# A change to a kernel

A Trainium2 kernel in raw Bass. Each change is traced through the code before it is run; then its result is given, and at the end why.

## The inputs

From the reference program:

~~~python
kernel_name = 'mk_gnn_ffn_d2_gnn_r32_20dd61'
~~~

The reference program's inputs, by name, type and shape:

~~~text
x: float32 [3125, 256]
src: int32 [53125]
dst: int32 [53125]
edge_attr_4: float32 [53125, 4]
edge_attr_8: float32 [53125, 8]
node_vec1: float32 [3125, 1]
L0_gnn_eps: float32 [1]
L0_gnn_W1: float32 [256, 512]
L0_gnn_b1: float32 [512]
L0_gnn_W2: float32 [512, 256]
L0_gnn_b2: float32 [256]
L0_gnn_gamma: float32 [256]
L0_gnn_beta: float32 [256]
L0_ffn_gate_w: float32 [256, 16]
L0_ffn_gate_b: float32 [16]
L0_ffn_w1: float32 [16, 256, 512]
L0_ffn_b1: float32 [16, 512]
L0_ffn_w2: float32 [16, 512, 256]
L0_ffn_b2: float32 [16, 256]
L0_ffn_gamma: float32 [256]
L0_ffn_beta: float32 [256]
L1_gnn_sc_w0: float32 [64, 64]
L1_gnn_sc_w1: float32 [64, 64]
L1_gnn_lin1_w0: float32 [64, 64]
L1_gnn_lin1_w1: float32 [64, 64]
L1_gnn_fc_w1: float32 [8, 64]
L1_gnn_fc_w2: float32 [64, 256]
L1_gnn_lin2_w00: float32 [64, 64]
L1_gnn_lin2_w01: float32 [64, 64]
L1_gnn_lin2_w10: float32 [64, 64]
L1_gnn_lin2_w11: float32 [64, 64]
L1_ffn_W1: float32 [256, 1024]
L1_ffn_b1: float32 [1024]
L1_ffn_Wg: float32 [1024, 8]
L1_ffn_bg: float32 [8]
L1_ffn_Wd: float32 [8, 1024, 256]
L1_ffn_bd: float32 [8, 256]
~~~

## The kernel

This version passes the check below. Parts that the changes do not touch are left out, as marked.

~~~python
from contextlib import ExitStack
import math
import concourse.bass as bass
from concourse import mybir
N, D = 3125, 256
E = 53125
P = 125
T = N // P
G = 5
NG = T // G
W = G * P
CUTS = [(0, 313), (313, W)]
# ... lines 13 to 15 left out
REC = 16
# ... lines 17 to 19 left out
SLOTS = 8
NEB = -(-NEB // SLOTS) * SLOTS
TOK = 128
# ... lines 23 to 26 left out
MUL = 64
INV_MUL = 1.0 / math.sqrt(MUL)
SILU_NORM = 1.679
# ... lines 30 to 37 left out
class Phase:
# ... lines 39 to 51 left out
    def sb(self, name, shape, dt=F32):
        return self.ctx.enter_context(self.nc.sbuf_tensor(f"{self.name}_{name}", shape, dt))
    def ps(self, name, shape, dt=F32):
        return self.ctx.enter_context(self.nc.psum_tensor(f"{self.name}_ps_{name}", shape, dt))
    def sem(self, name):
        self.taken.append(self.nc.alloc_semaphore(f"{self.name}_{name}"))
        return self.taken[-1]
    def sems(self, name, n):
        return [self.sem(f"{name}{j}") for j in range(n)]
def load_inputs(nc, k):
    with Phase(nc, "load") as ph:
# ... lines 63 to 65 left out
        loaded, zeroed, made = ph.sem("loaded"), ph.sem("zeroed"), ph.sem("made")
# ... lines 67 to 123 left out
def pass_on(eng, gate):
    eng.sem_inc(gate, 1)
# ... lines 126 to 131 left out
        self.out_done, self.gate = ph.sem("ln_out_done"), ph.sem("ln_gate")
# ... lines 133 to 172 left out
        def sb(name, shape, dt=F32):
            return held.enter_context(nc.sbuf_tensor(f"edges_{name}", shape, dt))
        e = Kept()
        e.rec = sb("rec", [128, EC, REC])
        e.onehot = sb("onehot", [128, ER, T, EG], BF16)
# ... lines 178 to 271 left out
def place_edges(nc, k, e):
    BG = T * EG
    with Phase(nc, "place") as ph:
# ... lines 275 to 287 left out
        rank_ready, rank_read, staged = ph.sem("rank_ready"), ph.sem("rank_read"), ph.sem("staged")
        scattered = ph.sems("scattered", G)
        tail_made, stored, tail_stored, gate = ph.sem("tail_made"), ph.sem("stored"), ph.sem("tail_stored"), ph.sem("gate")
# ... lines 291 to 385 left out
def row(buf, at, lo=0, hi=None, parts=P):
    return buf[0:parts, ds(at, 1), lo:hi].rearrange("p o d -> p (o d)")
def sum_neighbours(nc, k):
    with Phase(nc, "sum") as ph:
        rec = [ph.sb(f"rec{s}", [128, 2, REC]) for s in range(SLOTS)]
        got = [[ph.sb(f"got{s}{u}", [128, D]) for u in range(2)] for s in range(SLOTS)]
        onehot = [ph.sb(f"onehot{s}", [128, 2, P]) for s in range(SLOTS)]
        ps_sum = [ph.ps(f"sum{s}", [128, D]) for s in range(SLOTS)]
        rec_in, got_in = ph.sems("rec_in", SLOTS), ph.sems("got_in", SLOTS)
        summed, added = ph.sem("summed"), ph.sem("added")
        masked, gate = ph.sem("masked"), ph.sem("gate")
        block = ph.ctx.enter_context(nc.Block())
        @block.sync
        def _(sp):
            sp.sem_inc(summed, SLOTS)
            with sp.Fori(0, NEB // SLOTS) as i:
                for s in range(SLOTS):
                    n = i * SLOTS + s
                    start = sp.value_load(k.block_start[0:1, ds(n, 1)], min_val=0, max_val=E)
                    sp.wait_ge(summed, n + 1)
# ... lines 406 to 409 left out
        def _(pool):
            with pool.Fori(0, NEB // SLOTS) as i:
                for s in range(SLOTS):
                    pool.wait_ge(rec_in[s], i * 16 + 16)
                    pass_on(pool, gate)
                    for u in range(2):
                        pool.indirect_dma_start(
                            got[s][u][:, :], None, k.xn_dram,
                            bass.IndirectOffsetOnAxis(ap=rec[s][:, u, SRC:SRC + 1].bitcast(U32), axis=0)).then_inc(got_in[s], 16)
        @block.tensor
        def _(pe):
            with pe.Fori(0, NEB // SLOTS) as i:
                for s in range(SLOTS):
                    n = i * SLOTS + s
                    pe.wait_ge(added, n + 1)
                    pe.wait_ge(masked, n * 2 + 2)
# ... lines 426 to 428 left out
                    last.then_inc(summed, 1)
        @block.vector
        def _(dve):
            dve.memset(k.agg[:, :, 0:D], 0.0).then_inc(added, SLOTS)
            def add_sum(n, s):
                tile = dve.value_load(k.block_tile[0:1, ds(n, 1)], min_val=0, max_val=T - 1)
                dve.wait_ge(summed, n + 1 + SLOTS)
                dve.wait_ge(added, n + SLOTS)
                dve.tensor_tensor(row(k.agg, tile, 0, D), ps_sum[s][0:P, :], row(k.agg, tile, 0, D), ALU.add)\
                   .then_inc(added, 1)
            def turn(i, first=False):
                for s in range(SLOTS):
                    n = i * SLOTS + s
                    dve.wait_ge(rec_in[s], i * 16 + 16)
                    for u in range(2):
                        dve.tensor_scalar(onehot[s][:, u, :], k.iota[:, 0:P], k.block_node[:, ds(n, 1)],
                                          rec[s][:, u, DST:DST + 1], ALU.add, ALU.is_equal).then_inc(masked, 1)
# ... lines 446 to 451 left out
def gin_mlp(nc, k):
    HID = 512
    HC = HID // 128
    with Phase(nc, "gin") as ph:
# ... lines 456 to 458 left out
        hid = ph.sb("hid", [128, HC, W])
# ... lines 460 to 462 left out
        scale, shift = ph.sb("scale", [128, 2]), ph.sb("shift", [128, 2])
# ... lines 464 to 466 left out
        w_in = ph.sem("w_in")
        h_made, turned, kept = ph.sem("h_made"), ph.sem("turned"), ph.sem("kept")
        hid_sum, hid_made, out_sum, out_made = ph.sem("hid_sum"), ph.sem("hid_made"), ph.sem("out_sum"), ph.sem("out_made")
        step, bn_std = ph.sem("step"), ph.sem("bn_std")
        bn_made, bn_turned, x_made, gate = ph.sem("bn_made"), ph.sem("bn_turned"), ph.sem("x_made"), ph.sem("gate")
        block = ph.ctx.enter_context(nc.Block())
        @block.sync
        def _(sp):
            sp.dma_start(w1[:, :, :], k.L0_gnn_W1.rearrange("(c p) h -> p c h", p=128)).then_inc(w_in, 16)
            sp.dma_start(w2[:, :, :], k.L0_gnn_W2.rearrange("(c p) h -> p c h", p=128)).then_inc(w_in, 16)
        @block.vector
        def _(dve):
            dve.sem_inc(turned, G)
            with dve.Fori(0, NG) as i:
                for j in range(G):
                    dve.wait_ge(turned, i * G + j + 1)
                    pass_on(dve, gate)
                    dve.scalar_tensor_tensor(h[0:P, j, :], row(k.xn_sb, i * G + j), k.eps[0:P, 0:1], row(k.agg, i * G + j, 0, D),
                                             ALU.mult, ALU.add).then_inc(h_made, 1)
# ... lines 486 to 504 left out
            with dve.Fori(0, NG) as i:
                for m in range(2):
                    dve.wait_ge(bn_turned, i * G + 1)
                    pass_on(dve, gate)
                    dve.tensor_scalar(bn[:, m, :], h2[:, m, ds(i, 1), :].rearrange("p o w -> p (o w)"), scale[:, m:m + 1],
                                      shift[:, m:m + 1], ALU.mult, ALU.add).then_inc(bn_made, 1)
                for j in range(G):
                    dve.wait_ge(bn_turned, i * G + j + 2)
                    pass_on(dve, gate)
                    dve.tensor_tensor(row(k.x_sb, i * G + j), ps_t[j % 2][0:P, :, :].rearrange("p m w -> p (m w)"),
                                      row(k.x_sb, i * G + j), ALU.add).then_inc(x_made, 1)
        @block.scalar
        def _(act):
            with act.Fori(0, NG) as i:
                for j in range(G):
                    act.wait_ge(turned, i * G + j + 1 + G)
                    act.wait_ge(hid_sum, i * 2 * HC + 1)
                    pass_on(act, gate)
                    act.activation(h_t[:, :, j * P:(j + 1) * P], ps_t[j % 2][:, :, 0:P], ACT.Copy).then_inc(kept, 1)
                for c, (a, b) in enumerate(CUTS):
                    for m in range(HC):
                        act.wait_ge(hid_sum, i * 2 * HC + c * HC + m + 2)
                        act.wait_ge(out_sum, i * 4 + 1)
                        pass_on(act, gate)
                        act.activation(hid[:, m, a:b], ps_h[(c * HC + m) % 4][:, 0:b - a], ACT.Relu,
                                       bias=k.cols[:, GNN_B1 + m:GNN_B1 + m + 1]).then_inc(hid_made, 1)
# ... lines 531 to 539 left out
        def _(pe):
            pe.wait_ge(w_in, 32)
            pe.sem_inc(hid_sum, 1)
            pe.sem_inc(out_sum, 1)
            pe.sem_inc(bn_turned, 1)
            pe.sem_inc(kept, 2)
            pe.sem_inc(x_made, 2)
            with pe.Fori(0, NG) as i:
                for j in range(G):
                    pe.wait_ge(h_made, i * G + j + 1)
                    pe.wait_ge(kept, i * G + j + 1)
                    for m in range(2):
                        last = pe.transpose(ps_t[j % 2][:, m, 0:P], h[0:P, j, m * 128:(m + 1) * 128], k.ident[0:P, 0:P])
                    last.then_inc(turned, 1)
                pe.wait_ge(kept, i * G + G + 2)
                for c, (a, b) in enumerate(CUTS):
                    for m in range(HC):
                        n = c * HC + m
                        if c:
                            pe.wait_ge(hid_made, i * 2 * HC + n - 3)
# ... lines 560 to 562 left out
                        last.then_inc(hid_sum, 1)
                for c, (a, b) in enumerate(CUTS):
                    for m in range(2):
                        pe.wait_ge(hid_made, i * 2 * HC + 2 * HC)
                        for q in range(HC):
                            last = pe.matmul(ps_h[2 * c + m][:, 0:b - a], w2[:, q, m * 128:(m + 1) * 128], hid[:, q, a:b],
                                             start=(q == 0), stop=(q == HC - 1))
                        last.then_inc(out_sum, 1)
                pe.wait_ge(out_made, i * 4 + 4)
            with pe.Fori(0, NG) as i:
                pe.wait_ge(bn_made, i * 2 + 2)
                for j in range(G):
                    pe.wait_ge(x_made, i * G + j + 1)
                    for m in range(2):
                        last = pe.transpose(ps_t[j % 2][0:P, m, :], bn[:, m, j * P:(j + 1) * P], k.ident[:, :])
                    last.then_inc(bn_turned, 1)
class Experts:
    def __init__(self, nc, ctx, name, n, picks, hid, own_w1):
# ... lines 581 to 587 stand in the diff
        self.prob = sb("prob", [128, self.cols])
        self.slot_i = sb("slot_i", [128, self.cols], I32)
        self.block_expert = sb("block_expert", [128, self.blocks], I32)
        self.rows = nc.dram_tensor(f"{name}_rows", [self.blocks * TOK, D], F32, kind="Internal").ap()
        self.results = nc.dram_tensor(f"{name}_results", [self.blocks * TOK, D], F32, kind="Internal").ap()
def pick_slots(nc, k, m):
    n, cols = m.n, m.cols
    width = n * cols
    cuts = [(a, min(a + 400, width)) for a in range(0, width, 400)]
    chunks = [(c, min(128, width - c)) for c in range(0, width, 128)]
    with Phase(nc, f"{m.name}_slots") as ph:
        totals = ph.sb("totals", [128, len(chunks)])
        totals_b = ph.sb("totals_b", [128, len(chunks), 128])
        base, rank = ph.sb("base", [128, n, cols]), ph.sb("rank", [128, n, cols])
        start_e, count_e = ph.sb("start_e", [128, n + 1]), ph.sb("count_e", [128, n])
        blk_n, blk_end = ph.sb("blk_n", [128, n]), ph.sb("blk_end", [128, 2, n])
        pad = ph.sb("pad", [128, n])
        cmp, blk_f = ph.sb("cmp", [128, m.blocks, n]), ph.sb("blk_f", [128, m.blocks])
        slot_f = ph.sb("slot_f", [128, cols])
        zeros = ph.sb("zeros", [128, 4, D])
        ps_tot = ph.ps("tot", [128, len(chunks)])
        ps_base = [ph.ps(f"base{c}", [128, 400]) for c in range(len(cuts))]
        ps_rank = [ph.ps(f"rank{c}", [128, 400]) for c in range(len(cuts))]
# ... lines 611 to 613 left out
        flat = m.onehot[:, :, :].rearrange("p e c -> p (e c)")
# ... lines 615 to 618 left out
        def _(sp):
            sp.wait_ge(zero_made, 1)
            for at in range(0, m.blocks, 4):
                c = min(4, m.blocks - at)
                sp.dma_start(m.rows[at * TOK:(at + c) * TOK, :].rearrange("(p c) d -> p c d", c=c),
                             zeros[:, 0:c, :]).then_inc(zero_stored, 16)
            sp.wait_ge(zero_stored, 16 * -(-m.blocks // 4))
        @block.tensor
        def _(pe):
            for c, (at, w) in enumerate(chunks):
                last = pe.matmul(ps_tot[0:w, c:c + 1], flat[0:P, at:at + w], k.ones[0:P, 0:1], start=True, stop=True)
            last.then_inc(tot_ready, 1)
            for c, (a, b) in enumerate(cuts):
# ... lines 632 to 640 left out
        def _(dve):
# ... lines 642 to 647 left out
            for c, (at, w) in enumerate(chunks):
                chain(dve.tensor_copy(totals[0:w, c:c + 1], ps_tot[0:w, c:c + 1]))
                dve.tensor_copy(totals_b[0:w, c, :], totals[0:w, c:c + 1].to_broadcast([w, 128])).then_inc(totb_ready, 1)
# ... lines 651 to 681 left out
def send_rows(nc, k, m):
    with Phase(nc, f"{m.name}_send") as ph:
        row_st, idx_st = ph.sb("row_st", [128, G, D]), ph.sb("idx_st", [128, G, m.picks], I32)
        staged, gate = ph.sem("staged"), ph.sem("gate")
# ... lines 686 to 688 left out
        def _(dve):
            def stage(i, first=False):
                for j in range(G):
# ... lines 692 to 694 left out
                    dve.tensor_copy(row_st[0:P, j, :], row(k.xn_sb, i * G + j)).then_inc(staged, 1)
                    dve.tensor_copy(idx_st[0:P, j, :], m.slot_i[0:P, ds((i * G + j) * m.picks, m.picks)]).then_inc(staged, 1)
# ... lines 697 to 700 left out
        def _(pool):
            with pool.Fori(0, NG) as i:
                for j in range(G):
                    pool.wait_ge(staged, i * 2 * G + 2 * j + 2)
# ... lines 705 to 710 left out
def run_experts(nc, k, m, w1_dram, w2_dram, bias_row, function):
    HC = m.hid // 128
    S = 4
    with Phase(nc, f"{m.name}_run") as ph:
# ... lines 715 to 719 left out
        hid = [ph.sb(f"hid{b}", [128, HC, TOK]) for b in range(2)]
# ... lines 721 to 726 left out
        turned, kept, hid_sum, hid_made, res_sum, res_made = (
            ph.sem(x) for x in ("turned", "kept", "hid_sum", "hid_made", "res_sum", "res_made"))
        gate = ph.sem("gate")
# ... lines 730 to 752 left out
        def _(pe):
# ... lines 754 to 757 left out
            def hidden(n, i, s, b, banks_used=True):
                pe.wait_ge(kept, n + 1)
# ... lines 760 to 845 left out
def route_first(nc, k, m):
    with Phase(nc, "route0") as ph:
# ... lines 848 to 855 left out
        w_in, turned, kept, logit_sum = ph.sem("w_in"), ph.sem("turned"), ph.sem("kept"), ph.sem("logit_sum")
        spread, step, diff_made, ratio_made = ph.sem("spread"), ph.sem("step"), ph.sem("diff_made"), ph.sem("ratio_made")
        gate = ph.sem("gate")
        block = ph.ctx.enter_context(nc.Block())
        STEPS = 2 + 2 * G + 5
# ... lines 861 to 864 left out
        def _(dve):
            with dve.Fori(0, NG) as i:
                at = [i * STEPS]
# ... lines 868 to 919 left out
def combine(nc, k, m, bias_dram, norm):
    K = m.picks
    with Phase(nc, f"{m.name}_combine") as ph:
# ... lines 923 to 925 left out
        got = ph.sb("got", [128, G, K, D])
# ... lines 927 to 935 left out
        bias_sum, z_made, zn_made, stored, gate = (ph.sem(x) for x in ("bias_sum", "z_made", "zn_made", "stored", "gate"))
# ... lines 937 to 956 left out
        def _(dve):
            with dve.Fori(0, NG) as i:
                for j in range(G):
                    dve.tensor_copy(idx_st[0:P, j, :], m.slot_i[0:P, ds((i * G + j) * K, K)]).then_inc(idx_made, 1)
                for j in range(G):
                    cols = ds((i * G + j) * K, K)
                    dve.tensor_tensor(mix[0:P, j, :, :], m.onehot[0:P, :, cols],
                                      m.prob[0:P, cols].unsqueeze(1).to_broadcast([P, m.n, K]), ALU.mult).then_inc(mix_made, 1)
# ... lines 965 to 996 left out
        def _(act):
            with act.Fori(0, NG) as i:
                for j in range(G):
                    act.wait_ge(mix_turned, i * G + j + 1)
                    pass_on(act, gate)
                    act.activation(mix_t[:, j, :], ps_m[j % 2][0:m.n, 0:P], ACT.Copy).then_inc(mix_kept, 1)
# ... lines 1003 to 1005 left out
        def _(pe):
            pe.wait_ge(bias_in, 16)
            pe.sem_inc(mix_kept, 2)
            def tiles(i, first=False):
                for j in range(G):
                    pe.wait_ge(mixed, i * G + j + 1)
                    pe.wait_ge(mix_kept, i * G + j + 1)
                    pe.transpose(ps_m[j % 2][0:m.n, 0:P], mix_w[0:P, j, :], k.ident[0:P, 0:P]).then_inc(mix_turned, 1)
# ... lines 1014 to 1023 left out
def edge_table(nc, k):
    with Phase(nc, "table") as ph:
        ln = LayerNorm(ph)
        raw = ph.sb("raw", [128, 2, 2, 128])
# ... lines 1028 to 1033 left out
        raw_zero, raw_in, w_made = ph.sem("raw_zero"), ph.sem("raw_in"), ph.sem("w_made")
        apart, turned, kept, made, y_made, added = (ph.sem(x) for x in ("apart", "turned", "kept", "made", "y_made", "added"))
        stored, gate = ph.sem("stored"), ph.sem("gate")
        block = ph.ctx.enter_context(nc.Block())
        @block.gpsimd
        def _(pool):
            pool.memset(raw[:, :, :, :], 0.0).then_inc(raw_zero, 1)
        @block.sync
        def _(sp):
            sp.wait_ge(raw_zero, 1)
            for which, (w0, w1) in enumerate([(k.L1_gnn_lin1_w0, k.L1_gnn_lin1_w1), (k.L1_gnn_sc_w0, k.L1_gnn_sc_w1)]):
                sp.dma_start(raw[0:MUL, which, 0, 0:MUL], w0).then_inc(raw_in, 16)
                sp.dma_start(raw[MUL:128, which, 0, MUL:128], w1).then_inc(raw_in, 16)
                sp.dma_start(raw[0:MUL, which, 1, 0:MUL], w1).then_inc(raw_in, 16)
                sp.dma_start(raw[MUL:128, which, 1, MUL:128], w1).then_inc(raw_in, 16)
# ... lines 1049 to 1055 left out
        def _(dve):
            dve.wait_ge(raw_in, 128)
            dve.tensor_scalar(w[:, 0, :, :], raw[:, 0, :, :], INV_MUL, None, ALU.mult).then_inc(w_made, 1)
            dve.tensor_scalar(w[:, 1, :, :], raw[:, 1, :, :], INV_MUL * C_S, None, ALU.mult).then_inc(w_made, 1)
            with dve.Fori(0, NG) as i:
                ln_vector(dve, ln, i, lambda j: row(k.x_sb, i * G + j), lambda j: xs[0:P, j, :])
                for j in range(G):
                    dve.wait_ge(made, i * G + j + 1)
                    pass_on(dve, gate)
                    x, a = row(k.x_sb, i * G + j), k.node_a[0:P, ds(i * G + j, 1)]
                    dve.scalar_tensor_tensor(x[:, 0:MUL], ps_s[j % 2][0:P, 0:MUL], a, x[:, 0:MUL], ALU.mult, ALU.add).then_inc(added, 1)
                    dve.scalar_tensor_tensor(vectors_apart(x), ps_s[j % 2][0:P, MUL:D].rearrange("p (c u) -> p c u", c=3), a,
                                             vectors_apart(x), ALU.mult, ALU.add).then_inc(added, 1)
        @block.scalar
        def _(act):
            def tiles(i, first=False):
                ln_scalar(act, k, ln, i)
                for j in range(G):
                    act.wait_ge(ln.out_done, i * G + j + 1)
                    act.activation(xq[0:P, j, 0:MUL], xs[0:P, j, 0:MUL], ACT.Copy).then_inc(apart, 1)
                    act.activation(xq[0:P, j, MUL:D].rearrange("p (c u) -> p c u", c=3), vectors_apart(xs[0:P, j, :]), ACT.Copy)\
                       .then_inc(apart, 1)
                for j in range(G):
                    act.wait_ge(turned, i * G + j + 1)
                    act.activation(x_t[:, j, :, :], ps_t[j % 2][:, :, 0:P], ACT.Copy).then_inc(kept, 1)
                for j in range(G):
                    act.wait_ge(made, i * G + j + 1)
                    if not first:
                        act.wait_ge(stored, i * 16)
                    pass_on(act, gate)
                    act.activation(y[0:P, j, :], ps_y[j % 2][0:P, :], ACT.Copy, scale=k.node_a[0:P, ds(i * G + j, 1)])\
# ... lines 1087 to 1091 left out
        def _(pe):
            pe.wait_ge(w_made, 2)
            pe.sem_inc(kept, 2)
            def tiles(i, first=False):
                for j in range(G):
                    pe.wait_ge(apart, (i * G + j) * 2 + 2)
                    pe.wait_ge(kept, i * G + j + 1)
                    for q in range(2):
                        last = pe.transpose(ps_t[j % 2][:, q, 0:P], xq[0:P, j, q * 128:(q + 1) * 128], k.ident[0:P, 0:P])
                    last.then_inc(turned, 1)
                for j in range(G):
                    pe.wait_ge(kept, i * G + j + 3)
                    if not first or j >= 2:
                        pe.wait_ge(y_made, i * G + j - 1)
                        pe.wait_ge(added, (i * G + j - 1) * 2)
                    for which, ps in enumerate((ps_y, ps_s)):
                        for q in range(2):
                            last = pe.matmul(ps[j % 2][0:P, q * 128:(q + 1) * 128], x_t[:, j, q, :], w[:, which, q, :],
                                             start=True, stop=True)
                    last.then_inc(made, 1)
            tiles(0, first=True)
            with pe.Fori(1, NG) as i:
# ... lines 1114 to 1146 stand in the diff
                    start = sp.value_load(k.block_start[0:1, ds(n, 1)], min_val=0, max_val=E)
                    if not first:
                        sp.wait_ge(summed, n - SLOTS + 1)
                        pass_on(sp, gate)
                    sp.dma_start(rec[s][:, :, :], k.recs[ds(start, EB), :].rearrange("(p u) w -> p u w", u=2))\
                      .then_inc(rec_in[s], 16)
            turn(0, first=True)
            with sp.Fori(1, turns) as i:
                turn(i)
        @block.gpsimd
        def _(pool):
            with pool.Fori(0, turns) as i:
                for s in range(SLOTS):
                    pool.wait_ge(rec_in[s], i * 16 + 16)
                    pass_on(pool, gate)
                    for u in range(2):
                        pool.indirect_dma_start(
                            got[s][:, u, :, :].rearrange("p k v -> p (k v)"), None, k.y_dram,
# ... lines 1165 to 1182 stand in the diff
                    n, b = i * SLOTS + s, s % 2
# ... lines 1184 to 1198 stand in the diff
                        add_up(n - 2, b)
            turn(0, first=True)
            with pe.Fori(1, turns) as i:
                turn(i)
            pe.wait_ge(msg_made, NEB - 2)
            weigh(NEB - 1, 1)
            pe.wait_ge(added, NEB - 3)
            add_up(NEB - 2, 0)
            pe.wait_ge(added, NEB - 2)
            add_up(NEB - 1, 1)
        @block.scalar
        def _(act):
            def turn(i, first=False):
                for s in range(SLOTS):
                    n, b = i * SLOTS + s, s % 2
# ... lines 1214 to 1245 stand in the diff
                    dve.wait_ge(rec_in[s], i * 16 + 16)
                    if not first or s >= 2:
                        dve.wait_ge(summed, n - 1)
                    for u in range(2):
                        dve.tensor_scalar(onehot[b][:, u, :], k.iota[:, 0:P], k.block_node[:, ds(n, 1)],
                                          rec[s][:, u, DST:DST + 1], ALU.add, ALU.is_equal).then_inc(masked, 1)
# ... lines 1252 to 1271 stand in the diff
            with dve.Fori(1, turns) as i:
                turn(i)
            add_sum(NEB - 1, 1)
# ... lines 1275 to 1296 stand in the diff
                for j in range(G):
                    dve.wait_ge(turned, i * G + j + 1)
                    pass_on(dve, gate)
                    dve.tensor_copy(tile[0:P, j, :, :].rearrange("p k v -> p (k v)"), row(k.agg, i * G + j)).then_inc(staged, 1)
                for j in range(G):
                    dve.wait_ge(made, i * G + j + 1)
                    pass_on(dve, gate)
                    x, a = row(k.x_sb, i * G + j), k.node_a[0:P, ds(i * G + j, 1)]
                    dve.scalar_tensor_tensor(x[:, 0:MUL], ps_o[j % 2][0:P, 0:MUL], a, x[:, 0:MUL], ALU.mult, ALU.add).then_inc(added, 1)
                    dve.scalar_tensor_tensor(vectors_apart(x), ps_o[j % 2][0:P, MUL:D].rearrange("p (c u) -> p c u", c=3), a,
                                             vectors_apart(x), ALU.mult, ALU.add).then_inc(added, 1)
        @block.scalar
        def _(act):
            with act.Fori(0, NG) as i:
                for j in range(G):
                    act.wait_ge(turned, i * G + j + 1 + G)
                    act.activation(tile_t[:, j, :, :], ps_t[j % 2][:, :, 0:P], ACT.Copy).then_inc(kept, 1)
        @block.tensor
        def _(pe):
            pe.wait_ge(w_made, 1)
            pe.sem_inc(kept, 2)
            def tiles(i, first=False):
                for j in range(G):
                    pe.wait_ge(staged, i * G + j + 1)
                    pe.wait_ge(kept, i * G + j + 1)
                    for q in range(4):
                        last = pe.transpose(ps_t[j % 2][:, q, 0:P], tile[0:P, j, q, :], k.ident[0:P, 0:P])
                    last.then_inc(turned, 1)
                for j in range(G):
# ... lines 1326 to 1334 stand in the diff
                tiles(i)
def route_second(nc, k, m):
    HC = m.hid // 128
    with Phase(nc, "route1") as ph:
        ln = LayerNorm(ph)
        w1, wg = ph.sb("w1", [128, 2, m.hid]), ph.sb("wg", [128, HC, m.n])
        xs, x_t, hid = ph.sb("xs", [128, G, D]), ph.sb("x_t", [128, 2, W]), ph.sb("hid", [128, HC, W])
        logit, top, top_i = ph.sb("logit", [128, G, m.n]), ph.sb("top", [128, G, 8]), ph.sb("top_i", [128, G, 8], U32)
        top_f, total = ph.sb("top_f", [128, G]), ph.sb("total", [128, G])
        shifted, expd = ph.sb("shifted", [128, G, m.n]), ph.sb("expd", [128, G, m.n])
        ps_t = [ph.ps(f"t{s}", [128, 2, 128]) for s in range(2)]
        ps_h = [ph.ps(f"h{s}", [128, 512]) for s in range(4)]
        ps_l = ph.ps("l", [128, G, m.n])
        w_in, turned, kept, hid_sum, hid_made, logit_sum = (
            ph.sem(x) for x in ("w_in", "turned", "kept", "hid_sum", "hid_made", "logit_sum"))
        spread, step, shift_made, exp_made, gate = (ph.sem(x) for x in ("spread", "step", "shift_made", "exp_made", "gate"))
        block = ph.ctx.enter_context(nc.Block())
        STEPS = 1 + 2 * G + 4
        H2 = 2 * HC
        @block.sync
        def _(sp):
            sp.dma_start(w1[:, :, :], k.L1_ffn_W1.rearrange("(c p) h -> p c h", p=128)).then_inc(w_in, 16)
            sp.dma_start(wg[:, :, :], k.L1_ffn_Wg.rearrange("(c p) h -> p c h", p=128)).then_inc(w_in, 16)
        @block.vector
        def _(dve):
            with dve.Fori(0, NG) as i:
                at = [i * STEPS]
                def chain(ins):
                    at[0] = at[0] + 1
                    ins.then_inc(step, 1)
                    dve.wait_ge(step, at[0])
                    pass_on(dve, gate)
                ln_vector(dve, ln, i, lambda j: row(k.x_sb, i * G + j), lambda j: xs[0:P, j, :])
                dve.wait_ge(logit_sum, i * G + G)
                chain(dve.tensor_tensor(logit[0:P, :, :], ps_l[0:P, :, :], k.bg[0:P, :].unsqueeze(1).to_broadcast([P, G, m.n]), ALU.add))
# ... lines 1370 to 1373 left out
                dve.tensor_tensor(shifted[0:P, :, :], logit[0:P, :, :], top[0:P, :, 0:1].to_broadcast([P, G, m.n]), ALU.subtract)\
# ... lines 1375 to 1378 left out
                chain(dve.tensor_tensor(m.onehot[0:P, :, ds(i * G, G)], top_f[0:P, :].unsqueeze(1).to_broadcast([P, m.n, G]),
                                        k.iota[0:P, 0:m.n].unsqueeze(2).to_broadcast([P, m.n, G]), ALU.is_equal))
        @block.scalar
        def _(act):
            with act.Fori(0, NG) as i:
                ln_scalar(act, k, ln, i)
                for j in range(G):
                    act.wait_ge(ln.out_done, i * G + j + 1)
                    pass_on(act, gate)
                    act.activation(row(k.xn_sb, i * G + j), xs[0:P, j, :], ACT.Copy).then_inc(spread, 1)
                    act.wait_ge(turned, i * G + j + 1)
                    pass_on(act, gate)
                    act.activation(x_t[:, :, j * P:(j + 1) * P], ps_t[j % 2][:, :, 0:P], ACT.Copy).then_inc(kept, 1)
                for c, (a, b) in enumerate(CUTS):
                    for h in range(HC):
                        act.wait_ge(hid_sum, i * H2 + c * HC + h + 1)
                        act.activation(hid[:, h, a:b], ps_h[h % 4][:, 0:b - a], ACT.Gelu,
                                       bias=k.cols[:, FFN1_B1 + h:FFN1_B1 + h + 1]).then_inc(hid_made, 1)
# ... lines 1397 to 1399 left out
        def _(pe):
            pe.wait_ge(w_in, 32)
            pe.sem_inc(kept, 2)
            pe.sem_inc(hid_made, 4)
            with pe.Fori(0, NG) as i:
                for j in range(G):
                    pe.wait_ge(ln.out_done, i * G + j + 1)
                    pe.wait_ge(kept, i * G + j + 1)
                    for q in range(2):
                        last = pe.transpose(ps_t[j % 2][:, q, 0:P], xs[0:P, j, q * 128:(q + 1) * 128], k.ident[0:P, 0:P])
                    last.then_inc(turned, 1)
                pe.wait_ge(kept, i * G + G + 2)
                for c, (a, b) in enumerate(CUTS):
                    for h in range(HC):
                        pe.wait_ge(hid_made, i * H2 + c * HC + h + 1)
# ... lines 1415 to 1417 left out
                        last.then_inc(hid_sum, 1)
                pe.wait_ge(hid_made, i * H2 + H2 + 4)
# ... lines 1420 to 1439 left out
        def sb(name, shape, dt=F32):
            return ctx.enter_context(nc.sbuf_tensor(name, shape, dt))
        k.x_sb = sb("x_sb", [128, T, D])
        k.xn_sb = sb("xn_sb", [128, T, D])
        k.ident = sb("ident", [128, 128])
# ... lines 1445 to 1512 left out
~~~

## The check

Each version is built for the chip and then run in the instruction-level simulator with its race detector on. The run must end, and the outputs must be finite and agree with the reference within bounds. A version can fail by a data race, a semaphore race, a deadlock, NaN or inf, wrong values, a read of memory that it has not written, or a refusal by the build. The simulator fills memory that was never written with NaN and refuses most reads of bytes that still belong to an earlier tile. The race detector takes semaphore waits and drains, with what follows from them, as order. Queue order serves between TensorE's matmuls and transposes, except in the row-tile case below; on another engine it does not order a compute instruction's write after an earlier compute instruction's read, whatever the distance. It also counts as data races, when nothing orders them, two engines on one PSUM bank and 32-partition quadrant, reads included; two matmuls from different row tiles of one tiling mode into one bank and quadrant; and two Pool instructions in which different Q7 cores both read or both write the same 16 partitions, the cores being counted from each operand's start partition. A wait on an engine's compute instruction covers its earlier compute instructions. Most reads of SBUF or PSUM bytes last written under another tensor's name are refused, padding included.

## Change 1, to the kernel above

~~~diff
--- before.py
+++ after.py
@@ -581,7 +581,7 @@
         self.name, self.n, self.picks, self.hid, self.own_w1 = name, n, picks, hid, own_w1
         self.cols = T * picks
         self.blocks = (N * picks + n * (TOK - 1)) // TOK
-        self.blocks += self.blocks % 2
+        self.blocks += -self.blocks % 4
         def sb(what, shape, dt=F32):
             return ctx.enter_context(nc.sbuf_tensor(f"{name}_{what}", shape, dt))
         self.onehot = sb("onehot", [128, n, self.cols], BF16)
@@ -1114,33 +1114,34 @@
                 tiles(i)
 def sum_messages(nc, k):
     with Phase(nc, "msg") as ph:
-        fc1, fc2_raw, fc2 = ph.sb("fc1", [8, 64]), ph.sb("fc2_raw", [64, D]), ph.sb("fc2", [64, D])
+        fc1, fc2_raw, fc2 = ph.sb("fc1", [2 * REC, 128]), ph.sb("fc2_raw", [128, D]), ph.sb("fc2", [128, 4, MUL])
         rec = [ph.sb(f"rec{s}", [128, 2, REC]) for s in range(SLOTS)]
         got = [ph.sb(f"got{s}", [128, 2, 4, MUL]) for s in range(SLOTS)]
-        onehot = [ph.sb(f"onehot{s}", [128, 2, P]) for s in range(2)]
-        attr_t = [ph.sb(f"attr_t{s}", [8, 2 * 128]) for s in range(2)]
-        hid = [ph.sb(f"hid{s}", [64, 2 * 128]) for s in range(2)]
-        scaled = [ph.sb(f"scaled{s}", [128, 2, 4, MUL]) for s in range(2)]
-        part = [ph.sb(f"part{s}", [128, 2, 3, MUL]) for s in range(2)]
-        cross = [ph.sb(f"cross{s}", [128, 2, MUL]) for s in range(2)]
-        dot = [ph.sb(f"dot{s}", [128, 2, MUL]) for s in range(2)]
-        msg = [ph.sb(f"msg{s}", [128, 2, 4, 2, MUL]) for s in range(2)]
-        ps_e = [ph.ps(f"e{s}", [128, 512]) for s in range(2)]
-        ps_w = [ph.ps(f"w{s}", [128, 2, 4, MUL]) for s in range(2)]
-        ps_z = [ph.ps(f"z{s}", [128, 2 * D]) for s in range(2)]
+        onehot = [ph.sb(f"onehot{b}", [128, 2, P]) for b in range(2)]
+        onehot_ea0 = [ph.sb(f"onehot_ea0{b}", [128, 2, P]) for b in range(2)]
+        attr_t = [ph.sb(f"attr_t{b}", [2 * REC, 128]) for b in range(2)]
+        hid = [ph.sb(f"hid{b}", [128, 128]) for b in range(2)]
+        part = [ph.sb(f"part{b}", [128, 2, 3, MUL]) for b in range(2)]
+        dot = [ph.sb(f"dot{b}", [128, 2, MUL]) for b in range(2)]
+        msg = [ph.sb(f"msg{b}", [128, 2, 9, MUL]) for b in range(2)]
+        ps_e = [ph.ps(f"e{b}", [128, 512]) for b in range(2)]
+        ps_w = [ph.ps(f"w{b}", [128, 2, 4, MUL]) for b in range(2)]
+        ps_z = [ph.ps(f"z{b}", [128, 2, D]) for b in range(2)]
         w_in, w_made = ph.sem("w_in"), ph.sem("w_made")
         rec_in, got_in = ph.sems("rec_in", SLOTS), ph.sems("got_in", SLOTS)
         attr_turned, attr_kept, hid_sum, hid_made, w_sum = (
             ph.sem(x) for x in ("attr_turned", "attr_kept", "hid_sum", "hid_made", "w_sum"))
-        scaled_made, masked, msg_step, msg_made, summed, added = (
-            ph.sem(x) for x in ("scaled_made", "masked", "msg_step", "msg_made", "summed", "added"))
-        cleared, gate = ph.sem("cleared"), ph.sem("gate")
+        ea0_made, part_made, masked, msg_step, msg_made, summed, added = (
+            ph.sem(x) for x in ("ea0_made", "part_made", "masked", "msg_step", "msg_made", "summed", "added"))
+        fc1_zero, cleared, gate = ph.sem("fc1_zero"), ph.sem("cleared"), ph.sem("gate")
         block = ph.ctx.enter_context(nc.Block())
         turns = NEB // SLOTS
         @block.sync
         def _(sp):
-            sp.dma_start(fc1[:, :], k.L1_gnn_fc_w1).then_inc(w_in, 16)
-            sp.dma_start(fc2_raw[:, :], k.L1_gnn_fc_w2).then_inc(w_in, 16)
+            sp.wait_ge(fc1_zero, 1)
+            for u in range(2):
+                sp.dma_start(fc1[REC * u:REC * u + 8, 64 * u:64 * u + 64], k.L1_gnn_fc_w1).then_inc(w_in, 16)
+                sp.dma_start(fc2_raw[64 * u:64 * u + 64, :], k.L1_gnn_fc_w2).then_inc(w_in, 16)
             def turn(i, first=False):
                 for s in range(SLOTS):
                     n = i * SLOTS + s
@@ -1165,18 +1166,21 @@
                             bass.IndirectOffsetOnAxis(ap=rec[s][:, u, SRC:SRC + 1].bitcast(U32), axis=0)).then_inc(got_in[s], 16)
         @block.tensor
         def _(pe):
-            pe.wait_ge(w_made, 1)
+            pe.wait_ge(w_made, 4)
             def weigh(n, b):
                 pe.wait_ge(hid_made, n + 1)
                 for u in range(2):
-                    last = pe.matmul(ps_w[b][:, u, :, :].rearrange("p k v -> p (k v)"), hid[b][:, u * 128:(u + 1) * 128],
-                                     fc2[:, :], start=True, stop=True)
+                    last = pe.matmul(ps_w[b][:, u, :, :].rearrange("p k v -> p (k v)"), hid[b][64 * u:64 * u + 64, :],
+                                     fc2[64 * u:64 * u + 64, :, :].rearrange("p k v -> p (k v)"), start=True, stop=True)
                 last.then_inc(w_sum, 1)
             def add_up(n, b):
+                pe.wait_ge(ea0_made, 2 * n + 2)
                 pe.wait_ge(msg_made, n + 1)
-                for u in range(2):
-                    last = pe.matmul(ps_z[b][0:P, :], onehot[b][:, u, :], msg[b][:, u, :, :, :].rearrange("p k h v -> p (k h v)"),
-                                     start=(u == 0), stop=(u == 1))
+                for h, mask in enumerate((onehot_ea0[b], onehot[b])):
+                    for u in range(2):
+                        last = pe.matmul(ps_z[b][0:P, h, :], mask[:, u, :],
+                                         msg[b][:, u, 4 * h:4 * h + 4, :].rearrange("p k v -> p (k v)"),
+                                         start=(u == 0), stop=(u == 1))
                 last.then_inc(summed, 1)
             def turn(i, first=False):
                 for s in range(SLOTS):
@@ -1184,15 +1188,14 @@
                     pe.wait_ge(rec_in[s], i * 16 + 16)
                     if not first or s >= 2:
                         pe.wait_ge(hid_made, n - 1)
-                    for u in range(2):
-                        last = pe.transpose(ps_e[b][0:8, u * 128:(u + 1) * 128], rec[s][:, u, 0:8], k.ident[:, :])
-                    last.then_inc(attr_turned, 1)
+                    pe.transpose(ps_e[b][0:2 * REC, 0:128], rec[s][:, :, :].rearrange("p u w -> p (u w)"), k.ident[:, :])\
+                      .then_inc(attr_turned, 1)
                     if not first or s >= 1:
                         if not first or s >= 3:
                             pe.wait_ge(msg_made, n - 2)
                         weigh(n - 1, 1 - b)
                     pe.wait_ge(attr_kept, n + 1)
-                    pe.matmul(ps_e[b][0:64, 256:512], fc1[:, :], attr_t[b][:, :], start=True, stop=True).then_inc(hid_sum, 1)
+                    pe.matmul(ps_e[b][:, 128:256], fc1[:, :], attr_t[b][:, :], start=True, stop=True).then_inc(hid_sum, 1)
                     if not first or s >= 2:
                         if not first or s >= 4:
                             pe.wait_ge(added, n - 3)
@@ -1214,32 +1217,41 @@
                     act.wait_ge(attr_turned, n + 1)
                     if not first or s >= 2:
                         act.wait_ge(w_sum, n - 1)
-                    act.activation(attr_t[b][:, :], ps_e[b][0:8, 0:256], ACT.Copy).then_inc(attr_kept, 1)
+                    act.activation(attr_t[b][:, :], ps_e[b][0:2 * REC, 0:128], ACT.Copy).then_inc(attr_kept, 1)
                     act.wait_ge(hid_sum, n + 1)
-                    act.activation(hid[b][:, :], ps_e[b][0:64, 256:512], ACT.Silu, scale=1.0 / math.sqrt(8)).then_inc(hid_made, 1)
+                    act.activation(hid[b][:, :], ps_e[b][:, 128:256], ACT.Silu, scale=1.0 / math.sqrt(8)).then_inc(hid_made, 1)
+                    act.wait_ge(masked, 2 * n + 2)
+                    pass_on(act, gate)
+                    for u in range(2):
+                        act.activation(onehot_ea0[b][:, u, :], onehot[b][:, u, :], ACT.Copy, scale=rec[s][:, u, 8:9])\
+                           .then_inc(ea0_made, 1)
                     act.wait_ge(got_in[s], i * 32 + 32)
                     if not first or s >= 2:
                         act.wait_ge(msg_made, n - 1)
                     pass_on(act, gate)
                     for u in range(2):
-                        act.activation(scaled[b][:, u, :, :], got[s][:, u, :, :], ACT.Copy, scale=rec[s][:, u, 8:9])\
-                           .then_inc(scaled_made, 1)
+                        for c in range(3):
+                            last = act.activation(part[b][:, u, c, :], got[s][:, u, 1 + c, :], ACT.Copy,
+                                                  scale=rec[s][:, u, 9 + c:10 + c])
+                    last.then_inc(part_made, 1)
             turn(0, first=True)
             with act.Fori(1, turns) as i:
                 turn(i)
         @block.vector
         def _(dve):
             dve.memset(k.agg[:, :, :], 0.0).then_inc(cleared, 1)
-            dve.wait_ge(w_in, 32)
-            dve.tensor_scalar(fc2[:, :], fc2_raw[:, :], SILU_NORM / 8.0, None, ALU.mult).then_inc(cleared, 1)
-            dve.wait_ge(cleared, 2)
-            dve.tensor_scalar(fc2[:, MUL:2 * MUL], fc2[:, MUL:2 * MUL], 1.0 / math.sqrt(3.0), None, ALU.mult).then_inc(w_made, 1)
+            dve.memset(fc1[:, :], 0.0).then_inc(fc1_zero, 1)
+            dve.wait_ge(w_in, 64)
+            for at, (which, factor) in enumerate([(0, 1.0), (2, 1.0), (1, 1.0 / math.sqrt(3.0)), (3, 1.0)]):
+                dve.tensor_scalar(fc2[:, at, :], fc2_raw[:, which * MUL:(which + 1) * MUL], SILU_NORM / 8.0 * factor, None, ALU.mult)\
+                   .then_inc(w_made, 1)
             def add_sum(n, b, any_before=True):
                 tile = dve.value_load(k.block_tile[0:1, ds(n, 1)], min_val=0, max_val=T - 1)
                 dve.wait_ge(summed, n + 1)
                 if any_before:
                     dve.wait_ge(added, n)
-                dve.tensor_tensor(row(k.agg, tile), ps_z[b][0:P, :], row(k.agg, tile), ALU.add).then_inc(added, 1)
+                dve.tensor_tensor(row(k.agg, tile), ps_z[b][0:P, :, :].rearrange("p h v -> p (h v)"), row(k.agg, tile), ALU.add)\
+                   .then_inc(added, 1)
             def turn(i, first=False):
                 for s in range(SLOTS):
                     n, b = i * SLOTS + s, s % 2
@@ -1252,20 +1264,17 @@
                     w, y, m = ps_w[b], got[s], msg[b]
                     ea1 = rec[s][:, :, 9:12].unsqueeze(3).to_broadcast([128, 2, 3, MUL])
                     dve.wait_ge(got_in[s], i * 32 + 32)
-                    dve.tensor_tensor(part[b][:, :, :, :], y[:, :, 1:4, :], ea1, ALU.mult).then_inc(msg_step, 1)
                     dve.wait_ge(w_sum, n + 1)
-                    dve.tensor_tensor(cross[b][:, :, :], w[:, :, 2, :], y[:, :, 0, :], ALU.mult).then_inc(msg_step, 1)
-                    dve.wait_ge(msg_step, n * 3 + 1)
+                    dve.tensor_tensor(m[:, :, 0:9:8, :], w[:, :, 0:2, :], y[:, :, 0:1, :].to_broadcast([128, 2, 2, MUL]), ALU.mult)\
+                       .then_inc(msg_step, 1)
+                    dve.wait_ge(part_made, n + 1)
                     pass_on(dve, gate)
                     dve.tensor_reduce(dot[b][:, :, :], part[b][:, :, :, :].rearrange("p u c v -> p u v c"), AX.X, ALU.add)\
                        .then_inc(msg_step, 1)
-                    dve.wait_ge(scaled_made, 2 * n + 2)
-                    dve.tensor_tensor(m[:, :, 0, 0, :], w[:, :, 0, :], scaled[b][:, :, 0, :], ALU.mult)
-                    dve.tensor_tensor(m[:, :, 1:4, 1, :], w[:, :, 3, :].unsqueeze(2).to_broadcast([128, 2, 3, MUL]),
-                                      scaled[b][:, :, 1:4, :], ALU.mult)
-                    dve.wait_ge(msg_step, n * 3 + 3)
-                    dve.tensor_tensor(m[:, :, 1:4, 0, :], cross[b][:, :, :].unsqueeze(2).to_broadcast([128, 2, 3, MUL]), ea1, ALU.mult)
-                    dve.tensor_tensor(m[:, :, 0, 1, :], w[:, :, 1, :], dot[b][:, :, :], ALU.mult).then_inc(msg_made, 1)
+                    dve.tensor_tensor(m[:, :, 1:4, :], w[:, :, 3:4, :].to_broadcast([128, 2, 3, MUL]), y[:, :, 1:4, :], ALU.mult)
+                    dve.wait_ge(msg_step, n * 2 + 2)
+                    dve.tensor_tensor(m[:, :, 5:8, :], m[:, :, 8:9, :].to_broadcast([128, 2, 3, MUL]), ea1, ALU.mult)
+                    dve.tensor_tensor(m[:, :, 4, :], w[:, :, 2, :], dot[b][:, :, :], ALU.mult).then_inc(msg_made, 1)
                     if not first or s >= 1:
                         add_sum(n - 1, 1 - b, any_before=not first or s >= 2)
             turn(0, first=True)
@@ -1275,22 +1284,25 @@
 def update_nodes(nc, k):
     FACTOR = C_X / math.sqrt(20.0) / math.sqrt(2 * MUL)
     with Phase(nc, "update") as ph:
-        raw, w = ph.sb("raw", [128, 2, MUL]), ph.sb("w", [128, 2, MUL])
+        raw, w = ph.sb("raw", [128, 4, 128]), ph.sb("w", [128, 4, 128])
         tile = ph.sb("tile", [128, G, 4, 128])
         tile_t = ph.sb("tile_t", [128, G, 4, P])
         ps_t = [ph.ps(f"t{s}", [128, 4, 128]) for s in range(2)]
         ps_o = [ph.ps(f"o{s}", [128, D]) for s in range(2)]
-        raw_in, w_made, staged, turned, kept, made, added, gate = (
-            ph.sem(x) for x in ("raw_in", "w_made", "staged", "turned", "kept", "made", "added", "gate"))
+        raw_zero, raw_in, w_made, staged, turned, kept, made, added, gate = (
+            ph.sem(x) for x in ("raw_zero", "raw_in", "w_made", "staged", "turned", "kept", "made", "added", "gate"))
         block = ph.ctx.enter_context(nc.Block())
         @block.sync
         def _(sp):
-            for q, (wa, wb) in enumerate([(k.L1_gnn_lin2_w00, k.L1_gnn_lin2_w01), (k.L1_gnn_lin2_w10, k.L1_gnn_lin2_w11)]):
-                sp.dma_start(raw[0:MUL, q, :], wa).then_inc(raw_in, 16)
-                sp.dma_start(raw[MUL:128, q, :], wb).then_inc(raw_in, 16)
+            w00, w01, w10, w11 = k.L1_gnn_lin2_w00, k.L1_gnn_lin2_w01, k.L1_gnn_lin2_w10, k.L1_gnn_lin2_w11
+            sp.wait_ge(raw_zero, 1)
+            for q, (wa, wb) in enumerate([(w00, w11), (w11, w11), (w01, w10), (w10, w10)]):
+                sp.dma_start(raw[0:MUL, q, 0:MUL], wa).then_inc(raw_in, 16)
+                sp.dma_start(raw[MUL:128, q, MUL:128], wb).then_inc(raw_in, 16)
         @block.vector
         def _(dve):
-            dve.wait_ge(raw_in, 64)
+            dve.memset(raw[:, :, :], 0.0).then_inc(raw_zero, 1)
+            dve.wait_ge(raw_in, 128)
             dve.tensor_scalar(w[:, :, :], raw[:, :, :], FACTOR, None, ALU.mult).then_inc(w_made, 1)
             dve.sem_inc(turned, G)
             with dve.Fori(0, NG) as i:
@@ -1326,9 +1338,10 @@
                     pe.wait_ge(kept, i * G + j + 3)
                     if not first or j >= 2:
                         pe.wait_ge(added, (i * G + j - 1) * 2)
-                    for q in range(4):
-                        last = pe.matmul(ps_o[j % 2][0:P, q * MUL:(q + 1) * MUL], tile_t[:, j, q, :], w[:, min(q, 1), :],
-                                         start=True, stop=True)
+                    for h in range(2):
+                        for q in (h, h + 2):
+                            last = pe.matmul(ps_o[j % 2][0:P, h * 128:(h + 1) * 128], tile_t[:, j, q, :], w[:, q, :],
+                                             start=(q == h), stop=(q == h + 2))
                     last.then_inc(made, 1)
             tiles(0, first=True)
             with pe.Fori(1, NG) as i:
~~~

### Trace

1. The diff, hunk by hunk.
- `Experts`: `self.blocks` is rounded up to a multiple of 4 instead of 2. This sizes `block_expert`, `rows`, `results`, `cmp` and `blk_f`.
- `sum_messages` buffers: `fc1` [32,128], `fc2_raw` [128,256], `fc2` [128,4,64], new `onehot_ea0`, `attr_t` [32,128], `hid` [128,128], `msg` [128,2,9,64], `ps_z` [128,2,256]. `scaled` and `cross` go. New semaphores are `ea0_made`, `part_made` and `fc1_zero`. Sync waits on `fc1_zero` and issues four DMAs on `w_in`.
- TensorE: `w_made` wait becomes 4. `weigh` takes `hid` and `fc2` from partitions `64*u`. `add_up` runs two groups into `ps_z[b]`.
- TensorE turn: one transpose to `ps_e[b][0:32, 0:128]`, and the hidden matmul to `ps_e[b][:, 128:256]`.
- ScalarE writes `onehot_ea0` and `part`. VectorE zeroes `fc1`, waits `w_in` 64 and writes four `fc2` blocks.
- VectorE turn: new `msg` layout, two `msg_step` increments per block.
- `update_nodes`: `raw` and `w` become [128,4,128], with new `raw_zero`, eight DMAs and paired matmuls into `ps_o`.

2. Block count. The zeroing loop steps by 4 with `c = min(4, m.blocks - at)`, so a multiple of 4 gives full chunks and `zero_stored` still counts `16 * -(-m.blocks // 4)`. The lines of `run_experts` that consume `m.blocks` are left out.

3. Weight set-up. Is `fc1` written in full before the DMAs and the reads? `dve.memset(fc1[:, :], 0.0).then_inc(fc1_zero, 1)` meets `sp.wait_ge(fc1_zero, 1)`. The DMAs fill rows 0:8, columns 0:64 and rows 16:24, columns 64:128. Four DMAs give 64, equal to `dve.wait_ge(w_in, 64)`. `fc2_raw` gets rows 0:64 and 64:128, so all 128. Four `tensor_scalar` give `w_made` = 4, and `pe.wait_ge(w_made, 4)` carries the order on to TensorE for `fc1` too. The removed `dve.wait_ge(cleared, 2)` ordered the `agg` memset before the first `add_sum`. Now `dve.wait_ge(msg_step, n * 2 + 2)` at n = 0 waits on later VectorE instructions, which covers the memset.

4. The wider transpose. It reads `rec[s]` as [128, 32], all 16 record words for both `u`, where the old one read words 0:8. The `rec` DMA writes the whole tile from `k.recs`. Words that hold raw indices or padding meet zero rows of `fc1`, which is harmless only if they are finite; the lines that fill `k.recs` are left out. `ps_e[b]` is [128,512] fp32, 2048 bytes, one bank. ScalarE's copy of columns 0:128 is ordered before the hidden matmul by `pe.wait_ge(attr_kept, n + 1)`, and the transpose for n follows the Silu of n-2 through `pe.wait_ge(hid_made, n - 1)`.

5. `weigh`, shapes and banks. `ps_w[b]` is [128,2,4,64] fp32: 2·4·64·4 = 2048 bytes per partition, one bank. For u = 0 the operands are `hid[b][0:64, :]` and `fc2[0:64]`, K = 64, start partition 0. For u = 1 they are `hid[b][64:128, :]` and `fc2[64:128]`, K = 64, start partition 64. The Trainium skill, page "TensorE: Matmul & The Clock Gate", states that the row of the tile position follows the start partition of the SBUF operands, and that matmuls in distinct row groups run concurrently. So u = 0 is row tile 0 and u = 1 is row tile 64, both of 64 rows by 128 columns, one tiling mode. In the earlier version `hid[b]` was [64,256] and both matmuls started at partition 0, a single row tile.

6. Do the two matmuls share a bank and quadrant with nothing between them? u = 0 writes bytes 0:1024 of `ps_w[b]` and u = 1 writes bytes 1024:2048, each on partitions 0:128, so all four quadrants of the same bank. The loop body is `pe.wait_ge(hid_made, n + 1)`, the two matmuls, then `last.then_inc(w_sum, 1)`. The u = 0 matmul increments nothing and no wait or drain stands before the u = 1 matmul. The Trainium skill, page "PSUM — Partial Sum Buffer", says different row tiles cannot access one bank at the same time, that software must synchronise them, and that a different address in the same bank and quadrant still collides. The check grants queue order on TensorE except across row tiles and counts this pair as a data race. It arises at the first call, i = 0, s = 1, `weigh(0, 0)` into `ps_w[0]`, and again at every block up to `weigh(NEB - 1, 1)`.

7. Is that call reached? For n = 0: transpose after `rec_in[0]` ≥ 16, copy after `attr_turned` ≥ 1, matmul after `attr_kept` ≥ 1, Silu after `hid_sum` ≥ 1, giving `hid_made` = 1. For n = 1 TensorE transposes and enters `weigh(0, 0)`, whose wait for `hid_made` ≥ 1 is met. No wait on this path needs a later instruction.

8. `add_up` and `onehot_ea0`. `ps_z[b]` is 2·256·4 = 2048 bytes. Group h = 0 finishes both matmuls before h = 1 starts with `start=True`, which clears bits and leaves data, so columns 0:256 survive. All operands start at partition 0. ScalarE writes `onehot_ea0[b]` for n = 2 after `masked` ≥ 6; those VectorE writes followed `dve.wait_ge(summed, 1)`, so `add_up(0)` has read the old contents. VectorE rewrites `onehot[b]` for n = 2 after `summed` ≥ 1, and `add_up(0)` waited `ea0_made` ≥ 2, which orders ScalarE's reads.

9. `part`, `msg` and progress. ScalarE writes `part[b]` for n after `msg_made` ≥ n-1, past the reduce of n-2; one increment per block matches `dve.wait_ge(part_made, n + 1)`. Slots 0 and 8, 1:4, 5:8 and 4 cover all nine slots of `msg`. For n = 3, `msg_step` ≥ 8 covers the write of slot 8 and of `dot`. Each `tensor_tensor` has at most one PSUM input. VectorE block n needs `summed` ≥ n-1, given by `add_up(n-2)` in TensorE turn n, which needs only ScalarE's first two steps of n; ScalarE's `masked` wait comes after those, so no cycle forms.

10. Layout and `update_nodes`. `fc2` order is [0, 2, 1, 3]. Slots 0:4 hold w0·y0 and w3·y1..3, scaled by ea0 through the mask; slots 4:8 hold w1·dot/√3 and w2·y0·ea1. `agg` chunks q = 0..3 are then (A0, B1), (B2, B3), (C0, D1), (D2, D3), matching the weight pairs (w00, w11), (w11, w11), (w01, w10), (w10, w10). Output half h sums q = h and h+2, one group after the other. Eight DMAs give 128, and `raw_zero` orders the memset first.

11. Weighing. The waits, counts and layouts of steps 3 and 7 to 10 close. The unseen record words of step 4 leave only a possible NaN. The pair of matmuls in `weigh`, from row tiles 0 and 64 into one bank of `ps_w[b]` with no wait between them, is certain on every schedule and is met at block 0 of `sum_messages`. The run should stop there with a data race on PSUM.

Verdict before the run: it fails with a data race (chance of passing: 5 in 100).

### Result

The version failed with a data race.

~~~text
PsumBankConflict: PSUM bank conflict (core 0): PE WRITE(msg_ps_w0) and the earlier PE WRITE(msg_ps_w0) both use PSUM bank 2, partitions 0-31, and nothing orders them: the earlier instruction is PE instruction #1957 and engine PE is only synchronized with PE instructions through #1955. PSUM collision: two Tensor Engine matmuls from different row tiles (stationary operands at SBUF partitions 0 and 64, tiling mode 64x128) write the same PSUM bank quadrant (partitions 0-127 and 0-127) without ordering. The PE array runs different row tiles of one tiling mode concurrently; on trn2 this is NRT error 1004 (PSUM_COLLISION) at 4 or more fp32 columns per matmul and silently wrong sums at 1-2 columns.
Prior Instruction I-5314 :  PE Matmult wait:S[msg_hid_made]>=1 out=[dt.float32@msg_ps_w0_set:[[512, 128], [1, 256]]] in=[dt.float32@msg_fc2_set:[[256, 64], [1, 256]], dt.float32@msg_hid0_set:[[128, 64], [1, 128]]] start_tensor_calc=True stop_tensor_calc=True tile_size=(64, 128) tile_position=(0, 0) 
Current Instruction I-5315 :  PE Matmult out=[dt.float32@msg_ps_w0_set+256:[[512, 128], [1, 256]]] in=[dt.float32@msg_fc2_set+16384:[[256, 64], [1, 256]], dt.float32@msg_hid0_set+8192:[[128, 64], [1, 128]]] start_tensor_calc=True stop_tensor_calc=True tile_size=(64, 128) tile_position=(64, 0)  update:S[msg_w_sum]++1
~~~

## Trying a fix

Step 6 found this: I-5314 and I-5315 are the u = 0 and u = 1 matmuls of `weigh(0, 0)`, at tile positions (0, 0) and (64, 0), both into `msg_ps_w0`, bank 2. One matmul over all 128 rows, against a block-diagonal `fc2`, removes the second row tile.

~~~diff
--- before.py
+++ after.py
@@ -1115,5 +1115,5 @@
 def sum_messages(nc, k):
     with Phase(nc, "msg") as ph:
-        fc1, fc2_raw, fc2 = ph.sb("fc1", [2 * REC, 128]), ph.sb("fc2_raw", [128, D]), ph.sb("fc2", [128, 4, MUL])
+        fc1, fc2_raw, fc2 = ph.sb("fc1", [2 * REC, 128]), ph.sb("fc2_raw", [128, D]), ph.sb("fc2", [128, 2, 4, MUL])
         rec = [ph.sb(f"rec{s}", [128, 2, REC]) for s in range(SLOTS)]
         got = [ph.sb(f"got{s}", [128, 2, 4, MUL]) for s in range(SLOTS)]
@@ -1167,11 +1167,9 @@
         @block.tensor
         def _(pe):
-            pe.wait_ge(w_made, 4)
+            pe.wait_ge(w_made, 8)
             def weigh(n, b):
                 pe.wait_ge(hid_made, n + 1)
-                for u in range(2):
-                    last = pe.matmul(ps_w[b][:, u, :, :].rearrange("p k v -> p (k v)"), hid[b][64 * u:64 * u + 64, :],
-                                     fc2[64 * u:64 * u + 64, :, :].rearrange("p k v -> p (k v)"), start=True, stop=True)
-                last.then_inc(w_sum, 1)
+                pe.matmul(ps_w[b][:, :, :, :].rearrange("p u k v -> p (u k v)"), hid[b][:, :],
+                          fc2[:, :, :, :].rearrange("p u k v -> p (u k v)"), start=True, stop=True).then_inc(w_sum, 1)
             def add_up(n, b):
                 pe.wait_ge(ea0_made, 2 * n + 2)
@@ -1242,8 +1240,12 @@
             dve.memset(k.agg[:, :, :], 0.0).then_inc(cleared, 1)
             dve.memset(fc1[:, :], 0.0).then_inc(fc1_zero, 1)
+            dve.memset(fc2[:, :, :, :], 0.0).then_inc(cleared, 1)
+            dve.wait_ge(cleared, 2)
             dve.wait_ge(w_in, 64)
             for at, (which, factor) in enumerate([(0, 1.0), (2, 1.0), (1, 1.0 / math.sqrt(3.0)), (3, 1.0)]):
-                dve.tensor_scalar(fc2[:, at, :], fc2_raw[:, which * MUL:(which + 1) * MUL], SILU_NORM / 8.0 * factor, None, ALU.mult)\
-                   .then_inc(w_made, 1)
+                for u in range(2):
+                    dve.tensor_scalar(fc2[64 * u:64 * u + 64, u, at, :],
+                                      fc2_raw[64 * u:64 * u + 64, which * MUL:(which + 1) * MUL],
+                                      SILU_NORM / 8.0 * factor, None, ALU.mult).then_inc(w_made, 1)
             def add_sum(n, b, any_before=True):
                 tile = dve.value_load(k.block_tile[0:1, ds(n, 1)], min_val=0, max_val=T - 1)
~~~

`weigh` now issues one matmul with K = 128 and 512 fp32 columns, exactly one bank, so no second row tile exists. Zero blocks keep the two halves apart. Eight scalings match `w_made` 8, and two memsets match `cleared` 2. `fc2` grows by 1 KiB per partition, less than the removed `scaled` and `cross` freed. The main risk is a NaN or unwritten word among the record words of step 4, which the first fault could have hidden. Chance of passing: 86 in 100.

The patched version passed the check.

The run confirms that the block-diagonal `fc2` removes the PSUM race and that values agree; the patched version was not run on a chip. The patch cures the fault: one matmul leaves no pair to order. It gives up the two separate 64-row matmuls of `weigh` and adds zero blocks and a set-up wait, `dve.wait_ge(cleared, 2)`, whose need no run tested alone. No other printed place shows the same slip.

## Why change 1 failed

The deciding rule stands in the message and in the Trainium skill, page "PSUM — Partial Sum Buffer": different row tiles of one tiling mode must not write one bank and 32-partition quadrant at the same time, and software must order them. Before the change both matmuls also shared the bank, but `hid[b]` and `fc2` started at partition 0, one row tile, where queue order serves. A chip would be harmed too: the page gives error 1004 from 4 fp32 columns per matmul, and these write 256 (not run on a chip).

The trace in hindsight. Step 6 decided it, on the shapes of step 5. Step 9 overstated one need: of ScalarE's steps for n, TensorE turn n waits only for the first (`attr_kept`), not the first two, and the finding of no cycle still stands. Steps 2 and 4 rested on left-out lines: the use of `m.blocks` in `run_experts` and the filling of `k.recs`. The patched version keeps both changes, so in the simulator the rounded block count and the wider transpose over all 16 record words gave finite output within the bounds. The NaN that step 4 and the forecast left open did not appear.

To carry over. When a change moves matmul operands with K below 128 to different start partitions, the matmuls become different row tiles. Count the bytes of the PSUM output per partition and check that no two row tiles of one tiling mode write the same bank and 32-partition quadrant unless a wait that covers the earlier matmul or a drain stands between them.
